# A change to a kernel

A Trainium2 kernel in Tile for eight cores. Each change is traced through the code before it is run; then its result is given, and at the end why.

## The inputs

From the reference program:

~~~python
kernel_name = 'mk_flamingo_gated_d1_seqx_r4_aeed24'
~~~

The reference program's inputs, by name, type and shape, before any split over the cores:

~~~text
x: bfloat16 [16, 256, 256]
ctx_1024: bfloat16 [16, 256, 256]
g_xattn: bfloat16 [1]
g_ffn: bfloat16 [1]
L0_xattn_w_q: bfloat16 [256, 256]
L0_xattn_b_q: bfloat16 [256]
L0_xattn_w_k: bfloat16 [256, 256]
L0_xattn_b_k: bfloat16 [256]
L0_xattn_w_v: bfloat16 [256, 256]
L0_xattn_b_v: bfloat16 [256]
L0_xattn_w_o: bfloat16 [256, 256]
L0_xattn_b_o: bfloat16 [256]
L0_ffn_conf_w: bfloat16 [8, 256]
L0_ffn_conf_b: bfloat16 [8]
L0_ffn_gate_w: bfloat16 [8, 1024, 256]
L0_ffn_up_w: bfloat16 [8, 1024, 256]
L0_ffn_down_w: bfloat16 [8, 256, 1024]
L0_ffn_wealth: bfloat16 [8]
~~~

## The kernel

This version passes the check below.

~~~python
import concourse.bass as bass
import concourse.tile as tile
from concourse import mybir
BF = mybir.dt.bfloat16
F32 = mybir.dt.float32
I32 = mybir.dt.int32
U32 = mybir.dt.uint32
ALU = mybir.AluOpType
ACTF = mybir.ActivationFunctionType
AX = mybir.AxisListType
PSUM = bass.MemoryType.PSUM
GROUPS = [list(range(8))]
ALL8 = ("core_a", "core_b", "hbm")
def input_shard_spec():
    return {
        "x": (ALL8, None, None),
        "ctx_1024": (ALL8, None, None),
        "L0_ffn_gate_w": (None, ALL8, None),
        "L0_ffn_up_w": (None, ALL8, None),
        "L0_ffn_down_w": (None, None, ALL8),
    }
def kernel(tc, ins, outs):
    nc = tc.nc
    from contextlib import ExitStack
    with ExitStack() as es:
        sb = es.enter_context(tc.tile_pool(name="sb", bufs=1))
        wk = es.enter_context(tc.tile_pool(name="wk", bufs=2))
        es1 = es.enter_context(ExitStack())
        p1 = es1.enter_context(tc.tile_pool(name="p1", bufs=1))
        def row(ap):
            return ap.rearrange("(o n) -> o n", o=1)
        x_sb = sb.tile([128, 4, 256], BF, name="x_sb")
        ctx_sb = p1.tile([128, 4, 256], BF, name="ctx_sb")
        nc.sync.dma_start(out=x_sb[:], in_=ins["x"][:].rearrange("b (t p) d -> p (b t) d", p=128))
        nc.scalar.dma_start(out=ctx_sb[:], in_=ins["ctx_1024"][:].rearrange("b (t p) d -> p (b t) d", p=128))
        wnat = {}
        for i, n in enumerate(("q", "k", "v", "o")):
            wnat[n] = p1.tile([128, 2, 256], BF, name=f"wnat_{n}")
            eng = nc.sync if i % 2 == 0 else nc.scalar
            eng.dma_start(out=wnat[n][:], in_=ins[f"L0_xattn_w_{n}"][:].rearrange("(o p) d -> p o d", p=128))
        brow = {}
        for n in ("q", "k"):
            brow[n] = sb.tile([1, 16, 32], BF, name=f"brow_{n}")
            nc.vector.memset(brow[n][:], 0.0)
            if n == "k":
                nc.vector.memset(brow[n][:, :, 16:17], 1.0)
            nc.sync.dma_start(out=brow[n][:, :, 0:16], in_=row(ins[f"L0_xattn_b_{n}"][:]).rearrange("o (h d) -> o h d", d=16))
        for n in ("v", "o"):
            brow[n] = sb.tile([1, 256], BF, name=f"brow_{n}")
            nc.sync.dma_start(out=brow[n][:], in_=row(ins[f"L0_xattn_b_{n}"][:]))
        gate_sb = p1.tile([128, 8, 256], BF, name="gate_sb")
        up_sb = p1.tile([128, 8, 256], BF, name="up_sb")
        down_sb = p1.tile([128, 8, 2, 128], BF, name="down_sb")
        nc.sync.dma_start(out=gate_sb[:], in_=ins["L0_ffn_gate_w"][:].rearrange("e p d -> p e d"))
        nc.scalar.dma_start(out=up_sb[:], in_=ins["L0_ffn_up_w"][:].rearrange("e p d -> p e d"))
        nc.sync.dma_start(out=down_sb[:], in_=ins["L0_ffn_down_w"][:].rearrange("e (o p) i -> p e o i", p=128))
        misc = sb.tile([1, 32], BF, name="misc")
        nc.sync.dma_start(out=misc[:, 0:1], in_=row(ins["g_xattn"][:]))
        nc.sync.dma_start(out=misc[:, 1:2], in_=row(ins["g_ffn"][:]))
        nc.sync.dma_start(out=misc[:, 8:16], in_=row(ins["L0_ffn_conf_b"][:]))
        nc.sync.dma_start(out=misc[:, 16:24], in_=row(ins["L0_ffn_wealth"][:]))
        conf_sb = sb.tile([8, 256], BF, name="conf_sb")
        nc.sync.dma_start(out=conf_sb[:], in_=ins["L0_ffn_conf_w"][:])
        identf = sb.tile([128, 128], F32, name="identf")
        ident = sb.tile([128, 128], BF, name="ident")
        nc.gpsimd.memset(identf[:], 0.0)
        nc.gpsimd.affine_select(out=identf[:], in_=identf[:], compare_op=ALU.not_equal, fill=1.0, base=0, pattern=[[-1, 128]], channel_multiplier=1)
        nc.vector.tensor_copy(out=ident[:], in_=identf[:])
        ones = sb.tile([1, 256], BF, name="ones")
        nc.vector.memset(ones[:], 1.0)
        onesf = sb.tile([1, 128], F32, name="onesf")
        nc.vector.memset(onesf[:], 1.0)
        miscf = sb.tile([1, 32], F32, name="miscf")
        nc.vector.tensor_copy(out=miscf[:, 0:2], in_=misc[:, 0:2])
        nc.vector.tensor_copy(out=miscf[:, 8:24], in_=misc[:, 8:24])
        mhalf = sb.tile([128, 1], F32, name="mhalf")
        nc.vector.memset(mhalf[:], -0.5)
        iota8 = sb.tile([128, 8], F32, name="iota8")
        nc.gpsimd.iota(iota8[:], pattern=[[1, 8]], base=0, channel_multiplier=0, allow_small_or_imprecise_dtypes=True)
        all_w = [sb.tile([128, 8, 1536], BF, name=f"all_w{k}") for k in range(4)]
        with tc.tile_pool(name="ps1", bufs=1, space=PSUM) as ps:
            def pE():
                return ps.tile([128, 1024], F32, name="pE", tag="E", bufs=2)
            def pM(shape=(128, 512), dt=F32):
                return ps.tile(list(shape), dt, name="pM", tag="M", bufs=2)
            def pA(shape, dt=F32):
                return ps.tile(list(shape), dt, name="pA", tag="A", bufs=1)
            def pT(shape, dt=BF):
                return ps.tile(list(shape), dt, name="pT", tag="T", bufs=1)
            wT = {}
            for n in ("q", "k", "v", "o"):
                pt = pM((128, 2, 256), BF)
                for ib in range(2):
                    for ob in range(2):
                        nc.tensor.transpose(pt[:, ib, ob * 128:(ob + 1) * 128], wnat[n][:, ob, ib * 128:(ib + 1) * 128], ident[:])
                if n in ("q", "k"):
                    wT[n] = sb.tile([128, 2, 16, 32], BF, name=f"wT_{n}")
                    nc.gpsimd.memset(wT[n][:], 0.0)
                    nc.vector.tensor_copy(out=wT[n][:, :, :, 0:16], in_=pt[:].rearrange("p i (h d) -> p i h d", d=16))
                else:
                    wT[n] = sb.tile([128, 2, 256], BF, name=f"wT_{n}")
                    nc.vector.tensor_copy(out=wT[n][:], in_=pt[:])
            gps = pT((128, 2), F32)
            nc.tensor.matmul(gps[:], lhsT=onesf[:], rhs=miscf[:, 0:2], start=True, stop=True)
            tg = sb.tile([128, 2], F32, name="tg")
            nc.scalar.activation(out=tg[:], in_=gps[:], func=ACTF.Tanh)
            def layernorm(src_tile, t, dst):
                st = wk.tile([128, 6], F32, name="ln_st", tag="ln_st")
                mv = wk.tile([128, 2], F32, name="ln_mv", tag="ln_mv")
                rs = wk.tile([128, 1], F32, name="ln_rs", tag="ln_rs")
                nc.vector.bn_stats(out=st[:], in_=src_tile[:, t, :])
                nc.vector.bn_aggr(out=mv[:], in_=st[:])
                nc.vector.tensor_scalar(rs[:], mv[:, 1:2], 1e-5, None, ALU.add)
                nc.gpsimd.tensor_tensor(out=rs[:], in0=rs[:], in1=mhalf[:], op=ALU.pow)
                nc.vector.tensor_scalar(dst, src_tile[:, t, :], mv[:, 0:1], rs[:], ALU.subtract, ALU.mult)
            xn = sb.tile([128, 4, 256], BF, name="xn")
            xnT, ctxT, qp, kp, va = [], [], [], [], []
            for b in range(2):
                pt = pM((128, 2, 256), BF)
                for qt in range(2):
                    layernorm(x_sb, 2 * b + qt, xn[:, 2 * b + qt, :])
                    for ib in range(2):
                        nc.tensor.transpose(pt[:, ib, qt * 128:(qt + 1) * 128], xn[:, 2 * b + qt, ib * 128:(ib + 1) * 128], ident[:])
                xt = p1.tile([128, 2, 256], BF, name=f"xnT{b}")
                nc.scalar.copy(out=xt[:], in_=pt[:])
                pt = pM((128, 2, 256), BF)
                for qt in range(2):
                    for ib in range(2):
                        nc.tensor.transpose(pt[:, ib, qt * 128:(qt + 1) * 128], ctx_sb[:, 2 * b + qt, ib * 128:(ib + 1) * 128], ident[:])
                ct = p1.tile([128, 2, 256], BF, name=f"ctxT{b}")
                nc.vector.tensor_copy(out=ct[:], in_=pt[:])
                def proj(n, src):
                    pe = pE()
                    for g in range(4):
                        o = pe[:, g * 256:(g + 1) * 256]
                        for ib in range(2):
                            nc.tensor.matmul(o, lhsT=wT[n][:, ib, g * 4:(g + 1) * 4, :].rearrange("p h d -> p (h d)"), rhs=src[:, ib, :], start=(ib == 0), stop=False)
                        nc.tensor.matmul(o, lhsT=brow[n][:, g * 4:(g + 1) * 4, :].rearrange("p h d -> p (h d)"), rhs=ones[:], start=False, stop=True)
                    return pe
                pe = proj("q", xt)
                q = p1.tile([128, 4, 256], BF, name=f"qp{b}")
                nc.scalar.activation(out=q[:].rearrange("p g n -> p (g n)"), in_=pe[:], func=ACTF.Copy, scale=0.25)
                pe = proj("k", ct)
                k = p1.tile([128, 4, 256], BF, name=f"kp{b}")
                nc.vector.tensor_copy(out=k[:].rearrange("p g n -> p (g n)"), in_=pe[:])
                v = p1.tile([128, 2, 16, 17], BF, name=f"va{b}")
                nc.gpsimd.memset(v[:, :, :, 16:17], 1.0)
                pv = pM((128, 2, 256))
                for kt in range(2):
                    for ib in range(2):
                        nc.tensor.matmul(pv[:, kt, :], lhsT=ct[:, ib, kt * 128:(kt + 1) * 128], rhs=wT["v"][:, ib, :], start=(ib == 0), stop=False)
                    nc.tensor.matmul(pv[:, kt, :], lhsT=ones[:, 0:128], rhs=brow["v"][:], start=False, stop=True)
                nc.scalar.copy(out=v[:, :, :, 0:16], in_=pv[:].rearrange("p t (h d) -> p t h d", d=16))
                xnT.append(xt); ctxT.append(ct); qp.append(q); kp.append(k); va.append(v)
            my_w = [p1.tile([128, 1536], BF, name=f"my_w{k}") for k in range(4)]
            for e in range(8):
                pt = pM((128, 768), BF)
                for ib in range(2):
                    nc.tensor.transpose(pt[:, ib * 128:(ib + 1) * 128], gate_sb[:, e, ib * 128:(ib + 1) * 128], ident[:])
                    nc.tensor.transpose(pt[:, 256 + ib * 128:256 + (ib + 1) * 128], up_sb[:, e, ib * 128:(ib + 1) * 128], ident[:])
                    nc.tensor.transpose(pt[:, 512 + ib * 128:512 + (ib + 1) * 128], down_sb[:, e, ib, :], ident[:])
                nc.vector.tensor_copy(out=my_w[e // 2][:, (e % 2) * 768:(e % 2 + 1) * 768], in_=pt[:])
            with tc.collective(replica_groups=GROUPS, shared_outs=[w[:] for w in all_w], sems=4) as cc:
                for k in range(4):
                    inc = cc.remote_dma_broadcast_einops(all_w[k][:], my_w[k][:], remote_sem=cc.sems[k], repeat="R p f -> S p R f")
                    cc.wait_inc(cc.sems[k], inc, acquire=[all_w[k][:]])
            x1 = sb.tile([128, 4, 256], F32, name="x1")
            for b in range(2):
                mpad = p1.tile([128, 2, 16, 32], BF, name=f"mpad{b}")
                nc.gpsimd.memset(mpad[:], 0.0)
                att = p1.tile([128, 2, 256], BF, name=f"att{b}")
                for g in range(4):
                    for j in range(4):
                        h = g * 4 + j
                        pm = pM((128, 2, 256))
                        r = slice(32 * j, 32 * j + 32)
                        for qt in range(2):
                            nc.tensor.matmul(pm[:, qt, :], lhsT=qp[b][r, g, qt * 128:(qt + 1) * 128], rhs=kp[b][r, g, :], start=True, stop=True)
                        nc.vector.tensor_reduce(out=mpad[:, :, h, 16:17].rearrange("p t o -> p (t o)"), in_=pm[:], axis=AX.X, op=ALU.max, negate=True)
                    mt = pT((128, 256))
                    for qt in range(2):
                        nc.tensor.transpose(mt[:, qt * 128:(qt + 1) * 128], mpad[:, qt, g * 4:(g + 1) * 4, :].rearrange("p h d -> p (h d)"), ident[:])
                    qa = wk.tile([128, 256], BF, name="qa", tag="qa")
                    nc.vector.tensor_tensor(out=qa[:], in0=mt[:], in1=qp[b][:, g, :], op=ALU.add)
                    pa = pA((128, 2, 4, 17))
                    for jp in range(2):
                        pe = pE()
                        pev = pe[:].rearrange("p (j k q) -> p j k q", j=2, k=2)
                        for jj in range(2):
                            r = slice(32 * (2 * jp + jj), 32 * (2 * jp + jj) + 32)
                            for kb in range(2):
                                nc.tensor.matmul(pev[:, jj, kb, :], lhsT=kp[b][r, g, kb * 128:(kb + 1) * 128], rhs=qa[r, :], start=True, stop=True)
                        pt_ = wk.tile([128, 2, 2, 256], BF, name="pexp", tag="pexp", bufs=3)
                        nc.scalar.activation(out=pt_[:].rearrange("p j k q -> p (j k q)"), in_=pe[:], func=ACTF.Exp)
                        for jj in range(2):
                            j = 2 * jp + jj
                            for qt in range(2):
                                for kb in range(2):
                                    nc.tensor.matmul(pa[:, qt, j, :], lhsT=pt_[:, jj, kb, qt * 128:(qt + 1) * 128], rhs=va[b][:, kb, g * 4 + j, :], start=(kb == 0), stop=(kb == 1))
                    rc = wk.tile([128, 2, 4, 1], F32, name="rc", tag="rc")
                    nc.vector.reciprocal(out=rc[:], in_=pa[:, :, :, 16:17])
                    for qt in range(2):
                        nc.vector.tensor_tensor(
                            out=att[:, qt, g * 64:(g + 1) * 64].rearrange("p (h d) -> p h d", d=16),
                            in0=pa[:, qt, :, 0:16], in1=rc[:, qt].to_broadcast([128, 4, 16]), op=ALU.mult)
                pt = pM((128, 2, 256), BF)
                for qt in range(2):
                    for ib in range(2):
                        nc.tensor.transpose(pt[:, ib, qt * 128:(qt + 1) * 128], att[:, qt, ib * 128:(ib + 1) * 128], ident[:])
                aT = wk.tile([128, 2, 256], BF, name="aT", tag="aT")
                nc.scalar.copy(out=aT[:], in_=pt[:])
                po = pM((128, 2, 256))
                for qt in range(2):
                    for ib in range(2):
                        nc.tensor.matmul(po[:, qt, :], lhsT=aT[:, ib, qt * 128:(qt + 1) * 128], rhs=wT["o"][:, ib, :], start=(ib == 0), stop=False)
                    nc.tensor.matmul(po[:, qt, :], lhsT=ones[:, 0:128], rhs=brow["o"][:], start=False, stop=True)
                nc.vector.scalar_tensor_tensor(out=x1[:, 2 * b:2 * b + 2, :], in0=po[:], scalar=tg[:, 0:1], in1=x_sb[:, 2 * b:2 * b + 2, :], op0=ALU.mult, op1=ALU.add)
            xf = sb.tile([128, 4, 256], F32, name="xf")
            xTf = sb.tile([128, 2, 512], F32, name="xTf")
            xTb = sb.tile([128, 2, 512], BF, name="xTb")
            for t in range(4):
                layernorm(x1, t, xf[:, t, :])
                pt = pM((128, 2, 128))
                for ib in range(2):
                    nc.tensor.transpose(pt[:, ib, :], xf[:, t, ib * 128:(ib + 1) * 128], identf[:])
                nc.vector.tensor_copy(out=xTf[:, :, t * 128:(t + 1) * 128], in_=pt[:])
                nc.scalar.copy(out=xTb[:, :, t * 128:(t + 1) * 128], in_=pt[:])
            conf_f = sb.tile([8, 256], F32, name="conf_f")
            nc.vector.tensor_copy(out=conf_f[:], in_=conf_sb[:])
            pc = pT((128, 2, 8), F32)
            for ib in range(2):
                nc.tensor.transpose(pc[:, ib, :], conf_f[:, ib * 128:(ib + 1) * 128], identf[0:8, 0:8])
            confT = sb.tile([128, 2, 8], F32, name="confT")
            nc.vector.tensor_copy(out=confT[:], in_=pc[:])
            pw = pT((128, 8), F32)
            nc.tensor.matmul(pw[:], lhsT=onesf[:], rhs=miscf[:, 16:24], start=True, stop=True)
            wealth = sb.tile([128, 8], F32, name="wealth")
            nc.vector.tensor_copy(out=wealth[:], in_=pw[:])
            pl = pA((128, 4, 8))
            for t in range(4):
                for ib in range(2):
                    nc.tensor.matmul(pl[:, t, :], lhsT=xTf[:, ib, t * 128:(t + 1) * 128], rhs=confT[:, ib, :], start=(ib == 0), stop=False)
                nc.tensor.matmul(pl[:, t, :], lhsT=onesf[:], rhs=miscf[:, 8:16], start=False, stop=True)
            bids = sb.tile([128, 4, 8], F32, name="bids")
            nc.scalar.activation(out=bids[:], in_=pl[:], func=ACTF.Tanh, scale=0.5)
            nc.vector.tensor_scalar(bids[:], bids[:], 0.5, 0.5, ALU.mult, ALU.add)
            for t in range(4):
                nc.vector.tensor_tensor(out=bids[:, t, :], in0=bids[:, t, :], in1=wealth[:], op=ALU.mult)
            top = sb.tile([128, 4, 8], F32, name="top")
            idx = sb.tile([128, 4, 8], U32, name="idx")
            for t in range(4):
                nc.vector.max(out=top[:, t, :], in_=bids[:, t, :])
                nc.vector.max_index(out=idx[:, t, :], in_max=top[:, t, :], in_values=bids[:, t, :])
            idxf = sb.tile([128, 4, 2], F32, name="idxf")
            nc.vector.tensor_copy(out=idxf[:], in_=idx[:, :, 0:2])
            dw = sb.tile([128, 4, 1], F32, name="dw")
            w12 = sb.tile([128, 4, 2], F32, name="w12")
            nc.vector.tensor_tensor(out=dw[:], in0=top[:, :, 1:2], in1=top[:, :, 0:1], op=ALU.subtract)
            nc.scalar.activation(out=dw[:], in_=dw[:], func=ACTF.Exp)
            nc.vector.tensor_scalar(w12[:, :, 0:1], dw[:], 1.0, None, ALU.add)
            nc.vector.reciprocal(out=w12[:, :, 0:1], in_=w12[:, :, 0:1])
            nc.vector.tensor_tensor(out=w12[:, :, 1:2], in0=dw[:], in1=w12[:, :, 0:1], op=ALU.mult)
            nc.vector.tensor_scalar(w12[:], w12[:], tg[:, 1:2], None, ALU.mult)
            comb = sb.tile([128, 4, 8], F32, name="comb")
            tmp8 = sb.tile([128, 4, 8], F32, name="tmp8")
            for t in range(4):
                nc.vector.tensor_scalar(comb[:, t, :], iota8[:], idxf[:, t, 0:1], w12[:, t, 0:1], ALU.is_equal, ALU.mult)
                nc.vector.tensor_scalar(tmp8[:, t, :], iota8[:], idxf[:, t, 1:2], w12[:, t, 1:2], ALU.is_equal, ALU.mult)
            nc.vector.tensor_tensor(out=comb[:], in0=comb[:], in1=tmp8[:], op=ALU.add)
            pcT = pM((8, 512))
            for t in range(4):
                nc.tensor.transpose(pcT[:, t * 128:(t + 1) * 128], comb[:, t, :], identf[:])
            combT = sb.tile([8, 512], BF, name="combT")
            nc.vector.tensor_copy(out=combT[:], in_=pcT[:])
            sel8 = sb.tile([8, 8, 128], BF, name="sel8")
            for e in range(8):
                nc.vector.tensor_copy(out=sel8[:, e, :], in_=ident[0:8, e:e + 1].to_broadcast([8, 128]))
        es1.close()
        p2 = es.enter_context(tc.tile_pool(name="p2", bufs=1, reuse_waits="tile"))
        with tc.tile_pool(name="ps2", bufs=1, space=PSUM, reuse_waits="tile") as ps:
            yT = ps.tile([128, 2, 512], F32, name="yT", tag="y", bufs=1)
            for e in range(8):
                k, eo = e // 2, (e % 2) * 768
                pwb = ps.tile([128, 512], F32, name="pwb", tag="o", bufs=1)
                nc.tensor.matmul(pwb[:], lhsT=sel8[:, e, :], rhs=combT[:], start=True, stop=True)
                wb = wk.tile([128, 512], BF, name="wb", tag="wb")
                nc.scalar.copy(out=wb[:], in_=pwb[:])
                for r in range(8):
                    pg = ps.tile([128, 512], F32, name="pg", tag="g", bufs=2)
                    pu = ps.tile([128, 512], F32, name="pu", tag="u", bufs=2)
                    for ib in range(2):
                        nc.tensor.matmul(pg[:], lhsT=all_w[k][:, r, eo + ib * 128:eo + (ib + 1) * 128], rhs=xTb[:, ib, :], start=(ib == 0), stop=(ib == 1))
                    for ib in range(2):
                        nc.tensor.matmul(pu[:], lhsT=all_w[k][:, r, eo + 256 + ib * 128:eo + 256 + (ib + 1) * 128], rhs=xTb[:, ib, :], start=(ib == 0), stop=(ib == 1))
                    sg = wk.tile([128, 512], BF, name="sg", tag="sg", bufs=3)
                    nc.scalar.activation(out=sg[:], in_=pg[:], func=ACTF.Silu)
                    hw = wk.tile([128, 512], BF, name="hw", tag="hw", bufs=3)
                    nc.vector.tensor_tensor(out=hw[:], in0=pu[:], in1=sg[:], op=ALU.mult)
                    h2 = wk.tile([128, 512], BF, name="h2", tag="h2", bufs=3)
                    nc.vector.tensor_tensor(out=h2[:], in0=hw[:], in1=wb[:], op=ALU.mult)
                    for ob in range(2):
                        nc.tensor.matmul(yT[:, ob, :], lhsT=all_w[k][:, r, eo + 512 + ob * 128:eo + 512 + (ob + 1) * 128], rhs=h2[:], start=(e == 0 and r == 0), stop=(e == 7 and r == 7))
            ysb = p2.tile([128, 2, 512], F32, name="ysb")
            nc.vector.tensor_copy(out=ysb[:], in_=yT[:])
            res = p2.tile([128, 4, 256], BF, name="res")
            for t in range(4):
                po = ps.tile([128, 256], F32, name="po", tag="g", bufs=2)
                for ob in range(2):
                    nc.tensor.transpose(po[:, ob * 128:(ob + 1) * 128], ysb[:, ob, t * 128:(t + 1) * 128], identf[:])
                nc.vector.tensor_tensor(out=res[:, t, :], in0=po[:], in1=x1[:, t, :], op=ALU.add)
            every = p2.tile([128, 8, 1024], BF, name="every")
            with tc.collective(replica_groups=GROUPS, shared_outs=[every[:]], sems=1) as cc:
                inc = cc.remote_dma_broadcast_einops(every[:], res[:].rearrange("p t d -> p (t d)"), remote_sem=cc.sems[0], repeat="R p f -> S p R f")
                cc.wait_inc(cc.sems[0], inc, acquire=[every[:]])
            ov = outs[0][:].rearrange("(r b) (t p) d -> p r (b t) d", r=8, p=128)
            for r in range(8):
                eng = nc.sync if r % 2 == 0 else nc.scalar
                eng.dma_start(out=ov[:, r], in_=every[:, r, :].rearrange("p (t d) -> p t d", d=256))
~~~

## The check

Each version is built for the chip and then run in the instruction-level simulator with its race detector on. The run must end, and the outputs must be finite and agree with the reference within bounds. A version can fail by a data race, a semaphore race, a deadlock, NaN or inf, wrong values, a read of memory that it has not written, or a refusal by the build. The simulator fills memory that was never written with NaN and refuses most reads of bytes that still belong to an earlier tile. Tile gives a tile its slot at its first write; tiles of one tag take their slots in the order in which the code first writes them, while other ready work may be reordered; a deadlock over slots is found when the kernel is built. The race detector takes semaphore waits and drains, with what follows from them, as order. Queue order serves between TensorE's matmuls and transposes, except in the row-tile case below; on another engine it does not order a compute instruction's write after an earlier compute instruction's read, whatever the distance. It also counts as data races, when nothing orders them, two engines on one PSUM bank and 32-partition quadrant, reads included; two matmuls from different row tiles of one tiling mode into one bank and quadrant; and two Pool instructions in which different Q7 cores both read or both write the same 16 partitions, the cores being counted from each operand's start partition. A wait on an engine's compute instruction covers its earlier compute instructions. Most reads of SBUF or PSUM bytes last written under another tensor's name are refused, padding included.

## Change 1, to the kernel above

~~~diff
--- before.py
+++ after.py
@@ -1,8 +1,10 @@
 import concourse.bass as bass
 import concourse.tile as tile
-from concourse import mybir
+from concourse import dve_ops, mybir
 BF = mybir.dt.bfloat16
 F32 = mybir.dt.float32
+F16 = mybir.dt.float16
+ENGS = [mybir.EngineType.PE, mybir.EngineType.Activation, mybir.EngineType.DVE]
 I32 = mybir.dt.int32
 U32 = mybir.dt.uint32
 ALU = mybir.AluOpType
@@ -75,8 +77,14 @@
         nc.vector.tensor_copy(out=miscf[:, 8:24], in_=misc[:, 8:24])
         mhalf = sb.tile([128, 1], F32, name="mhalf")
         nc.vector.memset(mhalf[:], -0.5)
-        iota8 = sb.tile([128, 8], F32, name="iota8")
-        nc.gpsimd.iota(iota8[:], pattern=[[1, 8]], base=0, channel_multiplier=0, allow_small_or_imprecise_dtypes=True)
+        iota8 = sb.tile([128, 4, 2, 8], F32, name="iota8")
+        nc.gpsimd.iota(iota8[:], pattern=[[0, 4], [0, 2], [1, 8]], base=0, channel_multiplier=0, allow_small_or_imprecise_dtypes=True)
+        slots = sb.tile([128, 1024], F16, name="slots")
+        nc.gpsimd.iota(slots[:], pattern=[[1, 1024]], base=1, channel_multiplier=0, allow_small_or_imprecise_dtypes=True)
+        onesb = sb.tile([128, 128], BF, name="onesb")
+        nc.gpsimd.memset(onesb[:], 1.0)
+        tri = sb.tile([128, 128], BF, name="tri")
+        nc.gpsimd.affine_select(out=tri[:], in_=onesb[:], compare_op=ALU.is_gt, fill=0.0, base=0, pattern=[[1, 128]], channel_multiplier=-1)
         all_w = [sb.tile([128, 8, 1536], BF, name=f"all_w{k}") for k in range(4)]
         with tc.tile_pool(name="ps1", bufs=1, space=PSUM) as ps:
             def pE():
@@ -215,16 +223,16 @@
                         nc.tensor.matmul(po[:, qt, :], lhsT=aT[:, ib, qt * 128:(qt + 1) * 128], rhs=wT["o"][:, ib, :], start=(ib == 0), stop=False)
                     nc.tensor.matmul(po[:, qt, :], lhsT=ones[:, 0:128], rhs=brow["o"][:], start=False, stop=True)
                 nc.vector.scalar_tensor_tensor(out=x1[:, 2 * b:2 * b + 2, :], in0=po[:], scalar=tg[:, 0:1], in1=x_sb[:, 2 * b:2 * b + 2, :], op0=ALU.mult, op1=ALU.add)
-            xf = sb.tile([128, 4, 256], F32, name="xf")
-            xTf = sb.tile([128, 2, 512], F32, name="xTf")
-            xTb = sb.tile([128, 2, 512], BF, name="xTb")
+            xf = p1.tile([128, 4, 256], F32, name="xf")
+            xb = sb.tile([128, 4, 256], BF, name="xb")
+            xTf = p1.tile([128, 2, 512], F32, name="xTf")
             for t in range(4):
                 layernorm(x1, t, xf[:, t, :])
+                nc.scalar.copy(out=xb[:, t, :], in_=xf[:, t, :])
                 pt = pM((128, 2, 128))
                 for ib in range(2):
                     nc.tensor.transpose(pt[:, ib, :], xf[:, t, ib * 128:(ib + 1) * 128], identf[:])
                 nc.vector.tensor_copy(out=xTf[:, :, t * 128:(t + 1) * 128], in_=pt[:])
-                nc.scalar.copy(out=xTb[:, :, t * 128:(t + 1) * 128], in_=pt[:])
             conf_f = sb.tile([8, 256], F32, name="conf_f")
             nc.vector.tensor_copy(out=conf_f[:], in_=conf_sb[:])
             pc = pT((128, 2, 8), F32)
@@ -244,69 +252,157 @@
             bids = sb.tile([128, 4, 8], F32, name="bids")
             nc.scalar.activation(out=bids[:], in_=pl[:], func=ACTF.Tanh, scale=0.5)
             nc.vector.tensor_scalar(bids[:], bids[:], 0.5, 0.5, ALU.mult, ALU.add)
-            for t in range(4):
-                nc.vector.tensor_tensor(out=bids[:, t, :], in0=bids[:, t, :], in1=wealth[:], op=ALU.mult)
+            nc.vector.tensor_tensor(out=bids[:], in0=bids[:], in1=wealth[:].rearrange("p (o e) -> p o e", o=1).to_broadcast([128, 4, 8]), op=ALU.mult)
             top = sb.tile([128, 4, 8], F32, name="top")
             idx = sb.tile([128, 4, 8], U32, name="idx")
             for t in range(4):
                 nc.vector.max(out=top[:, t, :], in_=bids[:, t, :])
                 nc.vector.max_index(out=idx[:, t, :], in_max=top[:, t, :], in_values=bids[:, t, :])
-            idxf = sb.tile([128, 4, 2], F32, name="idxf")
-            nc.vector.tensor_copy(out=idxf[:], in_=idx[:, :, 0:2])
             dw = sb.tile([128, 4, 1], F32, name="dw")
             w12 = sb.tile([128, 4, 2], F32, name="w12")
             nc.vector.tensor_tensor(out=dw[:], in0=top[:, :, 1:2], in1=top[:, :, 0:1], op=ALU.subtract)
             nc.scalar.activation(out=dw[:], in_=dw[:], func=ACTF.Exp)
+            idxf = sb.tile([128, 4, 2, 1], F32, name="idxf")
+            nc.vector.tensor_copy(out=idxf[:], in_=idx[:, :, 0:2].rearrange("p t (k o) -> p t k o", o=1))
+            oh = sb.tile([128, 4, 2, 8], BF, name="oh")
+            nc.vector.tensor_tensor(out=oh[:], in0=iota8[:], in1=idxf[:].to_broadcast([128, 4, 2, 8]), op=ALU.is_equal)
+            sel = sb.tile([128, 4, 8], BF, name="sel")
+            nc.vector.tensor_tensor(out=sel[:], in0=oh[:, :, 0, :], in1=oh[:, :, 1, :], op=ALU.add)
+            before = sb.tile([128, 4, 8], BF, name="before")
+            pre = sb.tile([128, 4, 16], BF, name="pre")
+            to = sb.tile([128, 2, 8], BF, name="to")
+            nc.gpsimd.memset(before[:, 0, :], 0.0)
+            nc.gpsimd.memset(pre[:], 0.0)
+            for t in range(3):
+                nc.vector.tensor_tensor(out=before[:, t + 1, :], in0=before[:, t, :], in1=sel[:, t, :], op=ALU.add)
+            nc.vector.tensor_tensor(out=to[:, 0, :], in0=before[:, 3, :], in1=sel[:, 3, :], op=ALU.add)
+            nc.vector.tensor_tensor(out=pre[:, 0, 8:16], in0=before[:, 3, :], in1=sel[:, 3, :], op=ALU.add)
+            nc.vector.tensor_tensor(out=pre[:, 1, 8:16], in0=pre[:, 0, 7:15], in1=pre[:, 0, 6:14], op=ALU.add)
+            nc.vector.tensor_tensor(out=pre[:, 2, 8:16], in0=pre[:, 1, 8:16], in1=pre[:, 1, 6:14], op=ALU.add)
+            nc.vector.tensor_tensor(out=to[:, 1, :], in0=pre[:, 2, 8:16], in1=pre[:, 2, 4:12], op=ALU.add)
+            pns = pT((128, 16), F32)
+            nc.tensor.matmul(pns[:], lhsT=onesb[:], rhs=to[:].rearrange("p a e -> p (a e)"), start=True, stop=True)
+            prk = pA((128, 4, 8))
+            nc.tensor.matmul(prk[:].rearrange("p t e -> p (t e)"), lhsT=tri[:], rhs=sel[:].rearrange("p t e -> p (t e)"), start=True, stop=False)
+            nc.tensor.matmul(prk[:].rearrange("p t e -> p (t e)"), lhsT=onesb[:], rhs=before[:].rearrange("p t e -> p (t e)"), start=False, stop=True)
+            ns = sb.tile([128, 16], I32, name="ns")
+            nc.vector.tensor_scalar(ns[:, 0:8], pns[:, 0:8], 1.0, None, ALU.max)
+            nc.vector.tensor_copy(out=ns[:, 8:16], in_=pns[:, 8:16])
+            rk = sb.tile([128, 4, 8], F32, name="rk")
+            nc.vector.scalar_tensor_tensor(out=rk[:], in0=prk[:], scalar=1.0, in1=sel[:], op0=ALU.add, op1=ALU.mult)
+            base = sb.tile([128, 1, 8], F32, name="base")
+            nc.vector.tensor_copy(out=base[:, 0, :], in_=pns[:, 8:16])
+            place = sb.tile([128, 4, 1, 8], F32, name="place")
+            nc.vector.tensor_tensor(out=place[:, :, 0, :], in0=rk[:], in1=base[:].to_broadcast([128, 4, 8]), op=ALU.add)
+            prod = sb.tile([128, 4, 2, 8], F32, name="prod")
+            pos = sb.tile([128, 4, 2], F32, name="pos")
+            nc.vector.tensor_tensor(out=prod[:], in0=oh[:], in1=place[:].to_broadcast([128, 4, 2, 8]), op=ALU.mult)
+            nc.vector.tensor_reduce(out=pos[:], in_=prod[:], axis=AX.X, op=ALU.add)
             nc.vector.tensor_scalar(w12[:, :, 0:1], dw[:], 1.0, None, ALU.add)
             nc.vector.reciprocal(out=w12[:, :, 0:1], in_=w12[:, :, 0:1])
             nc.vector.tensor_tensor(out=w12[:, :, 1:2], in0=dw[:], in1=w12[:, :, 0:1], op=ALU.mult)
             nc.vector.tensor_scalar(w12[:], w12[:], tg[:, 1:2], None, ALU.mult)
-            comb = sb.tile([128, 4, 8], F32, name="comb")
-            tmp8 = sb.tile([128, 4, 8], F32, name="tmp8")
-            for t in range(4):
-                nc.vector.tensor_scalar(comb[:, t, :], iota8[:], idxf[:, t, 0:1], w12[:, t, 0:1], ALU.is_equal, ALU.mult)
-                nc.vector.tensor_scalar(tmp8[:, t, :], iota8[:], idxf[:, t, 1:2], w12[:, t, 1:2], ALU.is_equal, ALU.mult)
-            nc.vector.tensor_tensor(out=comb[:], in0=comb[:], in1=tmp8[:], op=ALU.add)
-            pcT = pM((8, 512))
-            for t in range(4):
-                nc.tensor.transpose(pcT[:, t * 128:(t + 1) * 128], comb[:, t, :], identf[:])
-            combT = sb.tile([8, 512], BF, name="combT")
-            nc.vector.tensor_copy(out=combT[:], in_=pcT[:])
-            sel8 = sb.tile([8, 8, 128], BF, name="sel8")
-            for e in range(8):
-                nc.vector.tensor_copy(out=sel8[:, e, :], in_=ident[0:8, e:e + 1].to_broadcast([8, 128]))
         es1.close()
         p2 = es.enter_context(tc.tile_pool(name="p2", bufs=1, reuse_waits="tile"))
+        w2 = es.enter_context(tc.tile_pool(name="w2", bufs=2, reuse_waits="tile"))
+        why = "counts of 512 tokens, clamped to 1 or more, and their prefix sums"
+        vals = []
+        for i in range(4):
+            lim = (1, 512) if i < 2 else (0, 1024)
+            vals += nc.values_load_multi_w_load_instructions(ns[0:1, 4 * i:4 * i + 4], engines=ENGS, min_val=lim[0], max_val=lim[1], skip_runtime_bounds_check_because=why)[1]
+        num, off = vals[:8], vals[8:]
+        regs = {}
+        for eng in (nc.tensor, nc.scalar, nc.vector):
+            regs[eng] = [eng.shape_register(e) for e in range(8)]
+            for e in range(8):
+                eng.move_shape([regs[eng][e]], [[(1, num[e])]])
         with tc.tile_pool(name="ps2", bufs=1, space=PSUM, reuse_waits="tile") as ps:
-            yT = ps.tile([128, 2, 512], F32, name="yT", tag="y", bufs=1)
+            ya = p2.tile([128, 1536], BF, name="ya")
+            yb = p2.tile([128, 1536], BF, name="yb")
+            picks, xgs = {}, {}
+            def shaped(ap, eng, e):
+                return ap.shape_from_register(regs[eng][e])
+            def mark(e):
+                picks[e] = w2.tile([128, 4, 512], BF, name="picks", tag="picks")
+                for t in range(4):
+                    nc.vector.tensor_scalar(shaped(picks[e][:, t, :], nc.vector, e), shaped(slots[:, 0:512], nc.vector, e), rk[:, t, e:e + 1], None, ALU.is_equal)
+            def gather(e):
+                px = ps.tile([128, 2, 512], F32, name="px", tag="s", bufs=1)
+                for t in range(4):
+                    for ib in range(2):
+                        nc.tensor.matmul(shaped(px[:, ib, :], nc.tensor, e), lhsT=xb[:, t, ib * 128:(ib + 1) * 128], rhs=shaped(picks[e][:, t, :], nc.tensor, e), start=(t == 0), stop=(t == 3))
+                xgs[e] = w2.tile([128, 2, 512], BF, name="xg", tag="xg")
+                nc.scalar.activation(out=shaped(xgs[e][:, 0, :], nc.scalar, e), in_=shaped(px[:, 0, :], nc.scalar, e), func=ACTF.Copy)
+                nc.vector.tensor_copy(out=shaped(xgs[e][:, 1, :], nc.vector, e), in_=shaped(px[:, 1, :], nc.vector, e))
+            wsel = p2.tile([128, 4, 1024], BF, name="wsel")
+            wselT = p2.tile([128, 8, 512], BF, name="wselT")
+            def weigh(t):
+                half = w2.tile([128, 2, 1024], BF, name="half", tag="half", bufs=1)
+                for k in range(2):
+                    nc.vector.tensor_scalar(half[:, k, :], slots[:], pos[:, t, k:k + 1], w12[:, t, k:k + 1], ALU.is_equal, ALU.mult)
+                nc.vector.tensor_tensor(out=wsel[:, t, :], in0=half[:, 0, :], in1=half[:, 1, :], op=ALU.add)
+            def turn(c):
+                pt = ps.tile([128, 512], BF, name="pwT", tag="s", bufs=1)
+                for t in range(4):
+                    nc.tensor.transpose(pt[:, t * 128:(t + 1) * 128], wsel[:, t, c * 128:(c + 1) * 128], ident[:])
+                nc.scalar.copy(out=wselT[:, c, :], in_=pt[:])
+            for ob in range(2):
+                zero = ps.tile([128, 2, 512], F32, name="zero", tag="y", bufs=1) if ob == 0 else zero
+                nc.vector.memset(zero[:, ob, :], 0.0)
+            mark(0)
+            gather(0)
+            pend = []
+            py = {}
+            def down(e, r, h):
+                k, eo = e // 2, (e % 2) * 768
+                if r == 0:
+                    py[e] = ps.tile([128, 2, 512], F32, name="py", tag="y", bufs=1)
+                for ob in range(2):
+                    nc.tensor.matmul(shaped(py[e][:, ob, :], nc.tensor, e), lhsT=all_w[k][:, r, eo + 512 + ob * 128:eo + 512 + (ob + 1) * 128], rhs=shaped(h[:], nc.tensor, e), start=(r == 0), stop=(r == 7))
+                if r == 7:
+                    nc.scalar.copy(out=ya[:, bass.ds(off[e], 512)], in_=py[e][:, 0, :])
+                    nc.vector.tensor_copy(out=yb[:, bass.ds(off[e], 512)], in_=py[e][:, 1, :])
             for e in range(8):
                 k, eo = e // 2, (e % 2) * 768
-                pwb = ps.tile([128, 512], F32, name="pwb", tag="o", bufs=1)
-                nc.tensor.matmul(pwb[:], lhsT=sel8[:, e, :], rhs=combT[:], start=True, stop=True)
-                wb = wk.tile([128, 512], BF, name="wb", tag="wb")
-                nc.scalar.copy(out=wb[:], in_=pwb[:])
                 for r in range(8):
                     pg = ps.tile([128, 512], F32, name="pg", tag="g", bufs=2)
                     pu = ps.tile([128, 512], F32, name="pu", tag="u", bufs=2)
                     for ib in range(2):
-                        nc.tensor.matmul(pg[:], lhsT=all_w[k][:, r, eo + ib * 128:eo + (ib + 1) * 128], rhs=xTb[:, ib, :], start=(ib == 0), stop=(ib == 1))
-                    for ib in range(2):
-                        nc.tensor.matmul(pu[:], lhsT=all_w[k][:, r, eo + 256 + ib * 128:eo + 256 + (ib + 1) * 128], rhs=xTb[:, ib, :], start=(ib == 0), stop=(ib == 1))
-                    sg = wk.tile([128, 512], BF, name="sg", tag="sg", bufs=3)
-                    nc.scalar.activation(out=sg[:], in_=pg[:], func=ACTF.Silu)
-                    hw = wk.tile([128, 512], BF, name="hw", tag="hw", bufs=3)
-                    nc.vector.tensor_tensor(out=hw[:], in0=pu[:], in1=sg[:], op=ALU.mult)
-                    h2 = wk.tile([128, 512], BF, name="h2", tag="h2", bufs=3)
-                    nc.vector.tensor_tensor(out=h2[:], in0=hw[:], in1=wb[:], op=ALU.mult)
-                    for ob in range(2):
-                        nc.tensor.matmul(yT[:, ob, :], lhsT=all_w[k][:, r, eo + 512 + ob * 128:eo + 512 + (ob + 1) * 128], rhs=h2[:], start=(e == 0 and r == 0), stop=(e == 7 and r == 7))
-            ysb = p2.tile([128, 2, 512], F32, name="ysb")
-            nc.vector.tensor_copy(out=ysb[:], in_=yT[:])
+                        nc.tensor.matmul(shaped(pg[:], nc.tensor, e), lhsT=all_w[k][:, r, eo + ib * 128:eo + (ib + 1) * 128], rhs=shaped(xgs[e][:, ib, :], nc.tensor, e), start=(ib == 0), stop=(ib == 1))
+                    for ib in range(2):
+                        nc.tensor.matmul(shaped(pu[:], nc.tensor, e), lhsT=all_w[k][:, r, eo + 256 + ib * 128:eo + 256 + (ib + 1) * 128], rhs=shaped(xgs[e][:, ib, :], nc.tensor, e), start=(ib == 0), stop=(ib == 1))
+                    sg = w2.tile([128, 512], BF, name="sg", tag="sg", bufs=3)
+                    nc.scalar.activation(out=shaped(sg[:], nc.scalar, e), in_=shaped(pg[:], nc.scalar, e), func=ACTF.Silu)
+                    h = w2.tile([128, 512], BF, name="h", tag="h", bufs=4)
+                    nc.vector.custom_op(dve_ops.TENSOR_MUL_SAT, out=shaped(h[:], nc.vector, e), in0=shaped(pu[:], nc.vector, e), in1=shaped(sg[:], nc.vector, e), s0=3e38, s1=-3e38)
+                    pend.append((e, r, h))
+                    if len(pend) > 2:
+                        down(*pend.pop(0))
+                    if r == 3 and e < 7:
+                        mark(e + 1)
+                    if r == 5 and e < 7:
+                        gather(e + 1)
+                if e < 4:
+                    weigh(e)
+                else:
+                    turn(2 * e - 8)
+                    turn(2 * e - 7)
+            while pend:
+                down(*pend.pop(0))
+            yn = p2.tile([128, 8, 2, 128], BF, name="yn")
+            for c in range(8):
+                pt = ps.tile([128, 2, 128], BF, name="pyn", tag="gu"[c % 2], bufs=2)
+                for ob, y in enumerate((ya, yb)):
+                    nc.tensor.transpose(pt[:, ob, :], y[:, c * 128:(c + 1) * 128], ident[:])
+                if c % 2:
+                    nc.scalar.copy(out=yn[:, c], in_=pt[:])
+                else:
+                    nc.vector.tensor_copy(out=yn[:, c], in_=pt[:])
             res = p2.tile([128, 4, 256], BF, name="res")
             for t in range(4):
-                po = ps.tile([128, 256], F32, name="po", tag="g", bufs=2)
-                for ob in range(2):
-                    nc.tensor.transpose(po[:, ob * 128:(ob + 1) * 128], ysb[:, ob, t * 128:(t + 1) * 128], identf[:])
+                po = ps.tile([128, 256], F32, name="po", tag="gu"[t % 2], bufs=2)
+                for c in range(8):
+                    nc.tensor.matmul(po[:], lhsT=wselT[:, c, t * 128:(t + 1) * 128], rhs=yn[:, c].rearrange("p o d -> p (o d)"), start=(c == 0), stop=(c == 7))
                 nc.vector.tensor_tensor(out=res[:, t, :], in0=po[:], in1=x1[:, t, :], op=ALU.add)
             every = p2.tile([128, 8, 1024], BF, name="every")
             with tc.collective(replica_groups=GROUPS, shared_outs=[every[:]], sems=1) as cc:
~~~

### Trace

1. Hunks in order.
- Imports: `dve_ops`, `F16`, `ENGS`.
- `iota8` becomes [128,4,2,8]. New `slots` (fp16, 1..1024), `onesb`, `tri`.
- `xf` and `xTf` move to `p1`. `xb` replaces `xTb`.
- Routing: `wealth` broadcast, `oh`, `sel`, `before`, `pre`, `to`, `pns` (tag T), `prk` (tag A), `ns`, `rk`, `base`, `place`, `prod`, `pos`. `comb`, `combT` and `sel8` go.
- Register loads of `ns` on three engines, plus shape registers for each.
- `ps2` tags: "s" (px, pwT), "y" (zero, py), "g" and "u" (pg, pu, pyn, po).
- New SBUF tiles: `ya`, `yb`, `picks`, `xg`, `wsel`, `wselT`, `half`, `h`, `yn`.

2. Constants. The iota on `slots` gives 1..1024, all exact in fp16. `tri` keeps 1 where j - p > 0, so `lhsT=tri` sums `sel` over tokens p < j. `affine_select` reads `onesb` after the Pool `memset` of it. Both operands start at partition 0, so each Q7 core stays on its own 16 partitions, and Tile supplies the wait.

3. Moved `xf` and `xTf`. Their last readers are the transposes, `xb` copies and `pl` matmuls, all before `es1.close()`. `xb` is written for t = 0..3 and stays in `sb` for `gather`. No read of `xTb` remains after the change.

4. Prefix sums. Let T be the counts.
- `pre[1,8+i]` = T[i-1] + T[i-2].
- `pre[2,8+i]` adds `pre[1,6+i]`, giving T[i-1..i-4].
- `to[1,i]` adds `pre[2,4+i]`, giving T[i-1..i-8].
- Trip i=0 reads indices 7, 6 and 4, zeroed by `memset(pre)`. Trip i=7 gives T[0..6].
- Per-partition values are at most 8, exact in bf16. `pns` sums them in fp32 up to 1024. The exclusive prefix is correct.

5. Ranks. `prk` takes the `tri` product (start=True), then the `onesb`-times-`before` product (start=False). Both write the same 32 columns of one bank, with no other group open there. `rk` = (prk+1)*sel, which is 0 for an unchosen token, and `slots` starts at 1, so 0 never matches. `pos` = prefix + rank, in 1..1024. `wsel` column c matches `slots` = c+1, the same position as `ya[:, off+rank-1]`. These agree.

6. SBUF space.
- `sb`: 98304 for `all_w`, plus about 27500 for the rest, gives near 125800.
- `wk`: about 9500.
- `p2`: 3072*2 + 8192 + 8192 + 4096 + 2048 + 16384 = 45056.
- `w2`: 8192 + 4096 + 4096 + 3072 + 4096 = 23552.
- Total is about 203900 against about 208 KiB, leaving about 9 KB.

7. PSUM space. "s" takes 2 banks, "y" 2, "g" 2 and "u" 2, so 8 of 8. `px` [128,2,512] F32 is 4 KiB, and each `ib` half is one bank. `pyn` and `po` fit one bank each.

8. Slot cycle on "s". `gather(0)` writes `px`, and its two evacuations release it. `turn` follows only when e >= 4, after `gather(e+1)` at r == 5. Each tile is read by copies emitted right after its writes. `pend` holds at most two entries before `down` drains one. `h` has 4 buffers, and at most three entries are live. No cycle appears.

9. Shaped operands. Expert 0 with n = `num[0]`: `mark(0)` writes picks[:, t, 0:n], and `gather` reads the same n columns. It writes px[:, ib, 0:n], and both copies read only n. `pg`, `pu`, `sg` and `h` are likewise written and read with n. Is an unwritten column read here? Every access up to `h` goes through `shaped(..., e)`, with the same count on all three engines. The unwritten tails are not touched.

10. The custom op takes `pu` from PSUM and `sg` from SBUF, so only one tensor input is in PSUM. Its limits of 3e38 leave finite products alone. The body of `TENSOR_MUL_SAT` is not printed, and neither are the rules of `shape_from_register` and the register loads. The verdict does not rest on them.

11. `down` for e=0. `py[0] = ps.tile(... tag="y", bufs=1)` is a new tile in the slot that `zero` held. For r = 0..7 the matmuls write `shaped(py[e][:, ob, :], nc.tensor, e)`, which is columns 0:n of each bank. At r == 7, `nc.scalar.copy(out=ya[:, bass.ds(off[e], 512)], in_=py[e][:, 0, :])` reads all 512 columns, with no `shaped`. The `yb` copy does the same on bank 1.

12. Who wrote columns n..511? 1024 choices spread over 8 experts average 128 per expert. The prefix of 1024 over 8 experts cannot leave every count at 512, so at least six experts have n < 512. For e=0 those columns were written by `nc.vector.memset(zero[:, ob, :], 0.0)`, under the name `zero`. For e=1 the tail was last written under `zero` or `py[0]`. Nothing writes it under the current `py`.

13. Does the zeroing close it? It makes the values finite, and `first_mm` clears only `has_written` bits, not data. So in arithmetic the tail is 0 or an old finite sum. The overrun into `ya` is overwritten by the next expert from `off[e+1]`, and after e=7 only columns 0:1024 are used. Numerically the scheme holds. The check, however, looks at ownership: `zero` and `py` are different tiles in one slot, and most reads of bytes last written under another tensor's name, such as these copies', are refused. No line writes the full width of `py` first.

14. Remaining places. `ya` offsets reach 1024, and 1024 + 512 = 1536 is the tile width, so bounds hold. Each count is at most 512, so columns 0:1024 are fully written. `wselT` chunks 0..7 are filled by `turn` for e = 4..7 (2e-8 and 2e-7), after `weigh(0..3)`. Different readers of the two `py` halves sit in different banks. `po` accumulates c = 0..7 in one bank.

15. Weighing. Routing, space, slots and final products trace correct. The one fault found is the full-width read of `py[e]`, whose tail still belongs to `zero` or an earlier `py`. It is met on every schedule at the first evacuated expert with fewer than 512 tokens, long before any output. The unprinted register and custom-op rules could stop the build earlier, but nothing shown points there. The forecast is a refused read of another tile's bytes.

Verdict before the run: it reads memory that it has not written, or goes out of bounds (chance of passing: 21 in 100).

### Result

The version read memory that it had not written, or went out of bounds.

~~~text
concourse.bass_interp.WorkerFailure: Worker process crashed during simulation: 1 (exit code 1), 2 (exit code 1), 3 (exit code 1), 5 (exit code 1), 7 (exit code 1), 8 (exit code 1)
Worker 1 raised RuntimeError: Attempt to read data for psum tensor py_1228 (id: 109) accessed memory that's potentially conflicting with
- zero_1178 (line 350, id: 101)
(The other workers' errors are in this exception's `raised`, and on stderr.)
~~~

## Trying a fix

Steps 12 and 13 found it. The read of `py_1228` (id 109) is the 512-column evacuation; its tail belongs to `zero_1178` (id 101), to which line 350 belongs. One tile must own both the zeroed tail and all the experts' sums, so `py[e]` becomes `zero`.

~~~diff
--- before.py
+++ after.py
@@ -357,5 +357,5 @@
                 k, eo = e // 2, (e % 2) * 768
                 if r == 0:
-                    py[e] = ps.tile([128, 2, 512], F32, name="py", tag="y", bufs=1)
+                    py[e] = zero
                 for ob in range(2):
                     nc.tensor.matmul(shaped(py[e][:, ob, :], nc.tensor, e), lhsT=all_w[k][:, r, eo + 512 + ob * 128:eo + 512 + (ob + 1) * 128], rhs=shaped(h[:], nc.tensor, e), start=(r == 0), stop=(r == 7))
~~~

The memset writes all 1024 columns of `zero` under the name that both evacuations now read. Later tails hold zeros or an earlier expert's finite sums, and the next expert overwrites their overrun in `ya` and `yb`. Space stays at 2 banks. Each expert's first matmul must now wait on the previous copies through the tile's accesses instead of a slot release. The chief risk is a second fault in register-shaped operands or dynamic offsets, which the first run may not have reached. Chance of passing: 82 in 100.

The patched version passed the check.

The passing run confirms the ownership cause and leaves no second fault for this check; the patched version was not run on a chip. The patch only quiets the check: the tag, the bytes and the stored values are as before. It gives up only the separate `py` tiles. "One tile must own both" is too strong: a full-width memset of each new `py[e]` before its matmuls would also give its tail an owner.

## Why change 1 failed

The rule is the check's: most reads of bytes last written under another tensor's name are refused, even when the bytes hold finite values. Before the change, `yT[:, ob, :]` was written at full width ahead of its full-width read.

On a chip (not run) the tail holds zeros or older finite sums, since the Trainium skill's PSUM page says `first_mm` clears bits, not data. The next expert's copy from `off[e+1]` overwrites the surplus, and after the last expert columns past 1024 go unread. Only the checker objects.

The trace in hindsight. The forecast was right, by the true cause, which steps 11 to 13 decided.

Step 8 is false in two places. "`pend` holds at most two entries before `down` drains one": `if len(pend) > 2` drains when it holds three. "after `gather(e+1)` at r == 5": for e = 7 no gather is issued, because of `e < 7`. Neither touches the outcome.

The byte totals of step 6 recount to about 203900. Step 10 left the custom op and register rules open; since the simulation reached a read of `py`, the build accepted them, and the patched version shows that they also give acceptable values. The trace named no second fault, and the run of the patched version met none.

To carry over. Where a change makes writes run-time sized but leaves a read at full width, check that the columns the sized writes leave out were written earlier in that same tile; a memset of another tile of the same tag does not count for this checker.
